# A change to a kernel

A Trainium2 kernel in raw Bass. Each change is traced through the code before it is run; then its result is given, and at the end why.

## The inputs

The reference program's inputs, by name, type and shape:

~~~text
x: float32 [4, 256, 128]
ctx_1024: float32 [4, 64, 128]
condB_tau: float32 [4]
fside_BxS2_0: float32 [4, 64]
L0_xcond_Wq: float32 [128, 128]
L0_xcond_bq: float32 [128]
L0_xcond_Wk: float32 [128, 128]
L0_xcond_bk: float32 [128]
L0_xcond_Wv: float32 [128, 128]
L0_xcond_bv: float32 [128]
L0_xcond_Wo: float32 [128, 128]
L0_xcond_bo: float32 [128]
L0_ffn_gate_w: float32 [128, 16]
L0_ffn_gate_b: float32 [16]
L0_ffn_shared_wg: float32 [128, 64]
L0_ffn_shared_wu: float32 [128, 64]
L0_ffn_shared_wd: float32 [64, 128]
L0_ffn_experts_wg: float32 [16, 128, 64]
L0_ffn_experts_wu: float32 [16, 128, 64]
L0_ffn_experts_wd: float32 [16, 64, 128]
L1_xcond_Wq: float32 [128, 128]
L1_xcond_bq: float32 [128]
L1_xcond_Wk: float32 [128, 128]
L1_xcond_bk: float32 [128]
L1_xcond_Wv: float32 [128, 128]
L1_xcond_bv: float32 [128]
L1_xcond_Wo: float32 [128, 128]
L1_xcond_bo: float32 [128]
L1_ffn_router_w: float32 [8, 128]
L1_ffn_w1: float32 [8, 128, 512]
L1_ffn_b1: float32 [8, 512]
L1_ffn_w2: float32 [8, 512, 128]
L1_ffn_b2: float32 [8, 128]
~~~

## The kernel

This version passes the check below. Parts that the changes do not touch are left out, as marked.

~~~python
from contextlib import ExitStack
import concourse.bass as bass
import numpy as np
from concourse import mybir
# ... lines 5 to 10 stand in the diff
P = 128
B, S, D = 4, 256, 128
S2 = 64
H, DK = 16, 8
NL = 2
NH = 2
BH = B // NH
QT = S // P
TH = BH * QT
TOK = TH * P
NP = H // 2
PR = 2 * DK
PARTS = 3
KSTK = 6 * PR
KROWS = KSTK + PARTS
QPART = (0, 0, 0, 1, 1, 2)
KPART = (0, 1, 2, 0, 1, 0)
E0, I0 = 16, 64
NC0 = E0 * I0 // P
E1, HID = 8, 512
NJ = HID // P
CAP = max(1, int(S * 2.0 / E1) + 1)
SLOTS = E1 * CAP
NM = 5
MS = SLOTS // NM
assert MS * NM == SLOTS and MS <= P
EPS = 1e-5
ISQ = float(1.0 / np.sqrt(np.float32(DK)))
ATT_G = (0, 1, 4, 5)
C_BQ, C_BK, C_B1, C_B2, C_GW, C_RW = 0, 2, 4, 4 + E1 * NJ, 4 + E1 * NJ + E1, 4 + E1 * NJ + E1 + E0
C_N = C_RW + E1
R_BV, R_BO, R_GB, R_TAU = 0, 2 * D, 4 * D, 4 * D + E0
# ... lines 43 to 49 stand in the diff
    out_tiles = out.rearrange("b (q p) d -> (b q) p d", p=P)
    with ExitStack() as ctx:
        def sb(name, shape, dt=F32):
            return ctx.enter_context(nc.sbuf_tensor(name, shape, dt))
        def sem(name):
            return ctx.enter_context(nc.semaphore(name))
        wT_sb = sb("wT_sb", [P, NL, 4, D])
        ctx_sb = sb("ctx_sb", [P, B, 2, S2])
# ... lines 58 to 64 stand in the diff
        w1_sb = sb("w1_sb", [P, E1, HID])
        w2_sb = sb("w2_sb", [P, E1, NJ, D])
        ident = fc[:, F_ID:F_ID + P]
        mask2 = fc[:, F_MASK:F_MASK + 2]
# ... lines 69 to 76 stand in the diff
        xnT = [sb(f"xnT{h}", [P, TOK]) for h in range(NH)]
        bn6 = sb("bn6", [P, TH, 6])
# ... lines 79 to 85 stand in the diff
        tau_s = sb("tau_s", [P, B])
        k32 = sb("k32", [P, B, S2])
        k_part = sb("k_part", [P, PARTS, B, S2], BF16)
        k_rest = sb("k_rest", [P, B, S2])
        k_masked = [sb(f"k_masked{l}", [P, PARTS, B, 2, S2], BF16) for l in range(NL)]
        k_stack = [sb(f"k_stack{l}", [KROWS, NP, B, 2 * S2], BF16) for l in range(NL)]
        v_blk = [sb(f"v_blk{l}", [P, B, NP, 2, DK + 1]) for l in range(NL)]
        dl32 = sb("dl32", [1, B, S2])
        dl_rest = sb("dl_rest", [1, B, S2])
        dl_parts = sb("dl_parts", [1, PARTS, B, 2, S2], BF16)
        negmax = sb("negmax", [P, TH, H])
        nm_parts = [sb(f"nm_parts{i}", [P, QT, PARTS, H], BF16) for i in range(BH)]
        nm_rest = sb("nm_rest", [P, QT, H])
        nmT = [sb(f"nmT{i}", [PARTS * H, S], BF16) for i in range(BH)]
        probs_sb = sb("probs_sb", [P, BH, NP, S])
        probs = [probs_sb[:, i] for i in range(BH)]
        rsum = sb("rsum", [P, TH, H])
        att = sb("att", [P, TH, H, DK])
        attT = sb("attT", [P, TOK])
# ... lines 105 to 116 left out
        wgt_parts = sb("wgt_parts", [P, TH, PARTS, E0], BF16)
        wgtT = sb("wgtT", [PARTS * E0, TOK], BF16)
        sg = [sb(f"sg{i}", [P, TOK]) for i in range(2)]
        hid0 = [sb(f"hid0{h}", [P, NC0 + 1, TOK]) for h in range(NH)]
# ... lines 121 to 125 left out
        score = [sb(f"score{h}", [P, QT, BH, E1]) for h in range(NH)]
# ... lines 127 to 132 left out
        ones_s = sb("ones_s", [BH * E1, S])
        slot_n = sb("slot_n", [BH * E1, S])
        slot = sb("slot", [BH * E1, S])
        slotT = sb("slotT", [P, QT, BH, E1])
# ... lines 137 to 142 stand in the diff
        xsel = free1[:, W1H:W1H + W1X].rearrange("p (e b c) -> p e b c", e=E1, b=BH)
        yT = free1[:, W1H + W1X:W1H + 2 * W1X].rearrange("p (b e c) -> p b e c", b=BH, e=E1)
        free2 = probs_sb[0:MS].rearrange("p i j s -> p (i j s)")
        gatedT = free2[:, 0:TH * NM * P].rearrange("m (i s) -> m i s", s=P)
        y = free2[:, TH * NM * P:TH * NM * P + BH * NM * D].rearrange("m (i d) -> m i d", d=D)
# ... lines 148 to 154 stand in the diff
        ld_wT = [sem(f"ld_wT{l}") for l in range(NL)]
# ... lines 156 to 162 stand in the diff
        ld_w1 = sem("ld_w1")
        ld_w2 = sem("ld_w2")
        q_hi_ready = sem("q_hi_ready")
        q_mid_ready = sem("q_mid_ready")
        q_lo_ready = sem("q_lo_ready")
        q_out = [sem(f"q_out{c}") for c in range(PARTS)]
        q_stacked = [sem(f"q_stacked{h}") for h in range(NH)]
        k_parts_ready = sem("k_parts_ready")
# ... lines 171 to 176 stand in the diff
        xn_ready = sem("xn_ready")
        xb_ready = sem("xb_ready")
        xT_done = sem("xT_done")
        xnT_ready = sem("xnT_ready")
        x_ready = sem("x_ready")
        fill_done = sem("fill_done")
# ... lines 183 to 238 left out
        def _(sp):
            def load_x(h):
                sp.dma_start(xs[h][:], x_tiles[TH * h:TH * h + TH].rearrange("t p d -> p t d")).then_inc(ld_x[h], 16)
            load_x(0)
# ... lines 243 to 251 stand in the diff
                    sp.dma_start(k_scratch[l, c], k_masked[l][:, c].rearrange("p b e k -> p (b e k)")).then_inc(k_out[c], 16)
                for c in range(PARTS):
                    sp.wait_ge(k_out[c], 16 * (l + 1))
                    src = k_scratch[l, c].rearrange("(j r) n -> r j n", r=PR)
                    for i in range(len(KPART)):
                        if KPART[i] == c:
                            dst = k_stack[l][PR * i:PR * (i + 1)].rearrange("r j b n -> r j (b n)")
                            sp.dma_start(dst, src).then_inc(k_stacked[l], 16)
            def q_bounce(a):
                h = a % NH
                for c, ready in enumerate((q_hi_ready, q_mid_ready, q_lo_ready)):
                    sp.wait_ge(ready, a + 1)
                    sp.dma_start(q_scratch[h, c], q_parts[h][:, c, :]).then_inc(q_out[c], 16)
                for c in range(PARTS):
                    sp.wait_ge(q_out[c], 16 * (a + 1))
                    src = q_scratch[h, c].rearrange("(j r) n -> r j n", r=PR)
# ... lines 268 to 282 stand in the diff
            for n in range(NH * TH):
                sp.wait_ge(out_ready, n + 1)
                sp.dma_start(out_tiles[n], xb[n // TH][:, n % TH, :]).then_inc(stored, 16)
            sp.wait_ge(stored, 16 * NH * TH)
        @block.gpsimd
        def _(pool):
            steps = [0]
            def link(ins):
# ... lines 291 to 305 stand in the diff
            pool.tensor_copy(dl_parts[:, 0, :, 1, :], dl_parts[:, 0, :, 0, :])
            link(pool.tensor_tensor(dl_rest[:], dl32[:], dl_parts[:, 0, :, 0, :], ALU.subtract))
            link(pool.tensor_copy(dl_parts[:, 1, :, 0, :], dl_rest[:]))
            pool.tensor_copy(dl_parts[:, 1, :, 1, :], dl_parts[:, 1, :, 0, :])
# ... lines 310 to 332 stand in the diff
                pool.wait_ge(onehot_ready, f + 1)
                if f:
                    pool.wait_ge(gatedT_done, 5 * f)
# ... lines 336 to 356 stand in the diff
            def q_hi(a):
                l, h = a // NH, a % NH
                act.wait_ge(q_done, a + 1)
# ... lines 360 to 363 left out
            def nmT_copy(a, bl):
                act.wait_ge(nmT_done, BH * a + bl + 1)
                act.activation(nmT[bl][:], ps7b[0:PARTS * H, 0:S], ACT.Copy).then_inc(nmT_ready, 1)
            def softmax_exp(a, bl):
                if a:
                    act.wait_ge(av_done, TH * (a - 1) + QT * (bl + 1))
                for n in range(NP // 2):
                    act.wait_ge(s2_done, (NP // 2) * (BH * a + bl) + n + 1)
# ... lines 372 to 374 left out
            def attT_copy(a):
                act.wait_ge(attT_done, a + 1)
                act.activation(attT[:], ps[:, 6, :], ACT.Copy).then_inc(attT_ready, 1)
# ... lines 378 to 380 left out
            def wgtT_copy(f):
                act.wait_ge(wgtT_done, f + 1)
                act.activation(wgtT[:], ps7b[0:PARTS * E0, 0:TOK], ACT.Copy).then_inc(wgtT_ready, 1)
            def silu(n):
                c = (NC0, *range(NC0))[n % (NC0 + 1)]
                m = I0 if c == NC0 else P
                act.wait_ge(up0_done, n + 1)
                f, i = divmod(n - 2, NC0 + 1)
                if n > 2:
                    act.wait_ge(hid0_ready, NC0 * f + i)
# ... lines 391 to 394 left out
            def gelu(f, e):
                u = e % 2
                act.wait_ge(up1_done, E1 * f + e + 1)
                for j in range(NJ):
                    src = ps[:, 2 * u + j // 2, (j % 2) * BH * CAP:(j % 2 + 1) * BH * CAP]
                    ins = act.activation(hid1[u][:, j, :], src, ACT.Gelu,
                                         bias=cols_sb[:, C_B1 + NJ * e + j:C_B1 + NJ * e + j + 1])
                ins.then_inc(hid1_ready, 1)
            def gatedT_copy(f, n):
                act.wait_ge(gatedT_done, 5 * f + n + 1)
                act.activation(gatedT[:, 4 * n:4 * n + 4, :], ps[0:MS, 6 + n % 2, :].rearrange("m (i s) -> m i s", i=4),
                               ACT.Copy).then_inc(gatedT_ready, 1)
            def xsel_copy(f):
                for bl in range(BH):
                    for k in range(2):
                        act.wait_ge(gather_done, 2 * (BH * f + bl) + k + 1)
                        src = ps[:, 2 * bl + k, 0:4 * CAP].rearrange("p (e c) -> p e c", e=4)
                        ins = act.activation(xsel[:, 4 * k:4 * k + 4, bl, :], src, ACT.Copy)
                    ins.then_inc(xsel_ready, 1)
            def attention(a, before_exp=(), hook=(), hook_late=()):
                for step in before_exp:
                    step()
                nmT_copy(a, 0)
                softmax_exp(a, 0)
                nmT_copy(a, 1)
                for step in hook:
                    step()
                softmax_exp(a, 1)
                for step in hook_late:
                    step()
# ... lines 425 to 430 left out
                        step()
            xnT_copy(0)
# ... lines 433 to 439 stand in the diff
            silu(0)
            attT_copy(1)
            wgtT_copy(0)
            for n in range(1, NC0 + 1):
# ... lines 444 to 447 left out
            silu(NC0 + 1)
            wgtT_copy(1)
            for n in range(1, NC0 + 1):
                silu(NC0 + 1 + n)
# ... lines 452 to 454 left out
            attention(2, hook_late=[lambda: xnT_copy(5), lambda: q_hi(3)])
            attention(3, before_exp=[lambda: attT_copy(2)], hook_late=[lambda: xnT_copy(6), lambda: router_exp(0)])
# ... lines 457 to 462 left out
        def _(dve):
# ... lines 464 to 469 left out
            def link(ins):
                mark(ins)
                settle()
            def stats(g):
                h = g % NH
                if g < NH:
                    dve.wait_ge(ld_x[h], 16)
                else:
                    dve.wait_ge(x_ready, g - 1)
                if g:
                    dve.wait_ge(stats_ready, g)
                for t in range(TH):
                    mark(dve.bn_stats(bn6[:, t, :], xs[h][:, t, :]))
                settle()
# ... lines 484 to 489 stand in the diff
                    dve.wait_ge(ld_rows, 16)
                    dve.wait_ge(ld_cols, 16)
                    dve.wait_ge(ld_fc, 16)
                    link(dve.tensor_scalar(tau_s[:], rows_sb[:, R_TAU:R_TAU + B], ISQ, None, ALU.mult))
                if l:
                    dve.wait_ge(k_parts_ready, PARTS * l)
                for b in range(B):
                    ins = dve.tensor_scalar(k32[:, b, :], ps[:, 4, b * S2:(b + 1) * S2],
                                            cols_sb[:, C_BK + l:C_BK + l + 1], tau_s[:, b:b + 1], ALU.add, ALU.mult)
                    if b == B - 1:
# ... lines 500 to 505 left out
                for c in range(PARTS):
                    link(dve.tensor_copy(k_part[:, c], rest[:]))
                    for e in range(2):
                        ins = dve.tensor_scalar(k_masked[l][:, c, :, e, :], k_part[:, c], mask2[:, e:e + 1], None, ALU.mult)
                    ins.then_inc(k_parts_ready, 1)
                    if c < PARTS - 1:
                        link(dve.tensor_tensor(k_rest[:], rest[:], k_part[:, c], ALU.subtract))
                        rest = k_rest
            def v_prep(l):
                dve.wait_ge(kv_done, 2 * l + 2)
                dve.wait_ge(fill_done, l + 1)
                v_ps = ps[:, 5, :].rearrange("p (b j e d) -> p b j e d", b=B, j=NP, e=2)
                bv = rows_sb[:, R_BV + l * D:R_BV + (l + 1) * D].rearrange("p (j e d) -> p j e d", j=NP, e=2)
                for e in range(2):
                    r = slice(S2 * e, S2 * (e + 1))
                    ins = dve.tensor_tensor(v_blk[l][r, :, :, e, 0:DK], v_ps[r, :, :, e, :],
                                            bv[r, :, e, :][:, None, :, :].broadcast_to([S2, B, NP, DK]), ALU.add)
                    ins.then_inc(v_ready, 1)
            def q_split(a):
                l, h = a // NH, a % NH
# ... lines 526 to 528 left out
                dve.scalar_tensor_tensor(q_rest[:], ps[:, 7, :], cols_sb[:, C_BQ + l:C_BQ + l + 1], q_parts[h][:, 0, :],
                                         ALU.add, ALU.subtract).then_inc(q_rest_ready, 1)
# ... lines 531 to 533 left out
                dve.tensor_tensor(q_parts[h][:, 2, :], q_rest[:], q_parts[h][:, 1, :], ALU.subtract).then_inc(q_lo_ready, 1)
            def score_max(t_all):
# ... lines 536 to 538 left out
                dve.tensor_reduce(negmax[:, t, :], ps[:, 2 * u:2 * u + 2, :].rearrange("p n (e k) -> p (n e) k", k=S2),
                                  AX.X, ALU.max, negate=True).then_inc(max_ready, 1)
            def max_parts(a, bl):
                nm = negmax[:, QT * bl:QT * bl + QT, :]
                dve.wait_ge(max_ready, TH * a + QT * (bl + 1))
                parts = nm_parts[bl]
# ... lines 545 to 547 left out
                link(dve.tensor_tensor(nm_rest[:], nm, parts[:, :, 0, :], ALU.subtract))
                link(dve.tensor_copy(parts[:, :, 1, :], nm_rest[:]))
                dve.tensor_tensor(parts[:, :, 2, :], nm_rest[:], parts[:, :, 1, :], ALU.subtract).then_inc(nm_ready, 1)
            def normalise_att(t_all):
# ... lines 552 to 554 left out
                av = ps[:, 2 * u + t // 2, 0:H * (DK + 1)].rearrange("p (e d) -> p e d", d=DK + 1)
                if t_all >= TH:
                    dve.wait_ge(att_ready, t_all - TH + 1)
                link(dve.reciprocal(rsum[:, t], av[:, :, DK]))
                dve.tensor_tensor(att[:, t], av[:, :, 0:DK], rsum[:, t][:, :, None].broadcast_to([P, H, DK]),
                                  ALU.mult).then_inc(att_ready, 1)
            def residual(g):
                h = g % NH
                if g in ATT_G:
                    dve.wait_ge(wo_done, ATT_G.index(g) + 1)
                else:
                    dve.wait_ge(down0_done, g - 1)
                dve.wait_ge(xb_ready, g + 1)
                dve.tensor_tensor(xs[h][:], ps[:, 6, :].rearrange("p (t d) -> p t d", t=TH), xb[h][:],
                                  ALU.add).then_inc(x_ready, 1)
            def gate_logits(f):
                dve.wait_ge(gate_done, f + 1)
                gb = rows_sb[:, R_GB:R_GB + E0][:, None, :].broadcast_to([P, TH, E0])
                dve.tensor_tensor(lg[:], ps[:, 7, 0:TH * E0].rearrange("p (t e) -> p t e", t=TH), gb,
                                  ALU.add).then_inc(gate_lg, 1)
            def route(f):
# ... lines 576 to 578 left out
                link(dve.tensor_scalar(sig[:], th[:], 0.5, 0.5, ALU.mult, ALU.add))
# ... lines 580 to 591 left out
                link(dve.tensor_tensor(wgt[:], pick[:, :, 0, :], pick[:, :, 1, :], ALU.add))
                link(dve.tensor_copy(wgt_parts[:, :, 0, :], wgt[:]))
                link(dve.tensor_tensor(wgt_rest[:], wgt[:], wgt_parts[:, :, 0, :], ALU.subtract))
                link(dve.tensor_copy(wgt_parts[:, :, 1, :], wgt_rest[:]))
                dve.tensor_tensor(wgt_parts[:, :, 2, :], wgt_rest[:], wgt_parts[:, :, 1, :],
                                  ALU.subtract).then_inc(wgt_ready, 1)
            def hidden0(n):
                f, i = divmod(n, NC0 + 1)
                c = (NC0, *range(NC0))[i]
                u = n % 2
                dve.wait_ge(silu_ready, n + 1)
                if c == NC0:
                    dve.tensor_tensor(hid0[f][0:I0, c, :], sg[u][0:I0, :], ps[0:I0, 2 * u + 1, :],
                                      ALU.mult).then_inc(gu_ready, 1)
                    return
                dve.tensor_tensor(sg[u][:], sg[u][:], ps[:, 2 * u + 1, :], ALU.mult).then_inc(gu_ready, 1)
                dve.wait_ge(wb_done, NC0 * f + c + 1)
                dve.wait_ge(gu_ready, n + 1)
                dve.tensor_tensor(hid0[f][:, c, :], sg[u][:], ps[:, 4 + c % 2, :], ALU.mult).then_inc(hid0_ready, 1)
            def router_softmax(f):
# ... lines 612 to 616 left out
                dve.tensor_tensor(rdif[:], r, rmax[:][:, :, None].broadcast_to([P, TH, E1]),
                                  ALU.subtract).then_inc(rdif_ready, 1)
            def router_scores(f):
# ... lines 620 to 622 left out
                link(dve.tensor_reduce(rtot[:], rexp[:], AX.X, ALU.add))
                link(dve.reciprocal(rrec[:], rtot[:]))
                dve.tensor_tensor(score[f][:].rearrange("p q b e -> p b q e"),
                                  rexp[:].rearrange("p (b q) e -> p b q e", b=BH),
                                  rrec[:].rearrange("p (b q) -> p b q", b=BH)[:, :, :, None].broadcast_to([P, BH, QT, E1]),
                                  ALU.mult).then_inc(score_ready, 1)
            def choose(f):
# ... lines 630 to 635 left out
                for _ in range(CAP // 8):
# ... lines 637 to 644 left out
                link(dve.scalar_tensor_tensor(chosen[:], work[:], -1.0, chosen[:], ALU.is_equal, ALU.add))
                link(dve.tensor_tensor_scan(slot_n[:], ones_s[:], chosen[:], 0.0, ALU.mult, ALU.add))
                dve.tensor_tensor(slot[:], slot_n[:], chosen[:], ALU.mult).then_inc(slot_ready, 1)
            def make_onehot(f):
# ... lines 649 to 653 left out
                dve.tensor_tensor(onehot[f][:].rearrange("p q b e c -> p (q b e) c"),
                                  iota_slot[:, None, :].broadcast_to([P, TH * E1, CAP]),
                                  slotT[:].rearrange("p q b e -> p (q b e)")[:, :, None].broadcast_to([P, TH * E1, CAP]),
                                  ALU.is_equal).then_inc(onehot_ready, 1)
            def y_bias(f, e):
# ... lines 659 to 661 left out
                src = ps[:, 4 + e % 2, 0:BH * CAP].rearrange("p (b c) -> p b c", b=BH)
                dve.tensor_scalar(yT[:, :, e, :], src, cols_sb[:, C_B2 + e:C_B2 + e + 1], None,
                                  ALU.add).then_inc(yT_ready, 1)
            def y_copy(f):
                for u, n in ((0, 8), (1, 2)):
                    dve.wait_ge(yTT_done, 2 * f + u + 1)
                    src = ps[0:MS, 2 * u:2 * u + 2, :].rearrange("m n (i d) -> m (n i) d", d=D)[:, 0:n, :]
                    dve.tensor_copy(y[:, 8 * u:8 * u + n, :], src).then_inc(y_ready, 1)
            def finish(f):
                for t in range(TH):
                    dve.wait_ge(scatter_done, TH * f + t + 1)
                    dve.tensor_tensor(xb[f][:, t, :], ps[:, 4 + t, 0:D], xs[f][:, t, :], ALU.add).then_inc(out_ready, 1)
            def attention(a, after_scores=(), before_values=(), after_values=()):
                for bl in range(BH):
                    for qt in range(QT):
                        score_max(TH * a + QT * bl + qt)
                    max_parts(a, bl)
                for step in after_scores:
                    step()
                for t in range(2):
                    normalise_att(TH * a + t)
                for step in before_values:
                    step()
                for t in range(2, TH):
                    normalise_att(TH * a + t)
# ... lines 687 to 703 stand in the diff
                hidden0(n)
                if n == 4:
                    gate_logits(1)
                    route(1)
# ... lines 708 to 725 stand in the diff
                y_bias(0, e)
                if e == 1:
                    router_softmax(1)
# ... lines 729 to 740 left out
        def _(pe):
# ... lines 742 to 746 left out
            def turn_x(g):
                h = g % NH
                claim(B7, xnT_ready, g + 1)
                if g == 0:
                    pe.wait_ge(ld_fc, 16)
                for t in range(TH):
                    pe.wait_ge(xn_ready, TH * g + t + 1)
                    ins = pe.transpose(ps[:, 7, t * P:(t + 1) * P], xn[h][:, t, :], ident)
                ins.then_inc(xT_done, 1)
            def project_q(a):
                l, h = a // NH, a % NH
                claim(B7, q_rest_ready, a + 1)
                if h == 0:
                    pe.wait_ge(ld_wT[l], 16)
                pe.matmul(ps[:, 7, :], wT_sb[:, l, 0, :], xnT[h][:], start=True, stop=True).then_inc(q_done, 1)
            def project_kv(l):
                if l == 0:
                    pe.wait_ge(ld_ctx, 32)
                    pe.wait_ge(ld_wT[0], 16)
                else:
                    pe.wait_ge(ld_wT[1], 16)
                claim(B4, k32_ready, l + 1)
                pe.matmul(ps[:, 4, 0:B * S2].rearrange("p (b k) -> p b k", b=B), wT_sb[:, l, 1, :], ctx_sb[:, :, 0, :],
                          start=True, stop=True).then_inc(kv_done, 1)
                claim(B5, v_ready, 2 * (l + 1))
                for b in range(B):
                    ins = pe.matmul(ps[:, 5, b * D:(b + 1) * D], ctx_sb[:, b].rearrange("d e k -> d (e k)"), wT_sb[:, l, 2, :], start=True, stop=True)
                ins.then_inc(kv_done, 1)
            def scores(a, t):
                l, h, b = a // NH, a % NH, BH * (a % NH) + t // QT
                u = t % 2
# ... lines 778 to 783 stand in the diff
                    ins = pe.matmul(ps[:, 2 * u + j // 4, (j % 4) * P:(j % 4 + 1) * P],
                                    q_stack[h][:, j, t * P:(t + 1) * P], k_stack[l][:, j, b, :], start=True, stop=True)
                ins.then_inc(s1_done, 1)
            def turn_max(a, bl):
# ... lines 788 to 797 stand in the diff
                claim(B4 + n % 2, probs_ready, (NP // 2) * (BH * a + bl) + n + 1)
                if n == 0:
                    pe.wait_ge(nmT_ready, BH * a + bl + 1)
                for i in range(2):
                    j = 2 * n + i
                    dst = ps[:, 4 + n % 2, i * S:(i + 1) * S]
                    pe.matmul(dst, k_stack[l][:, j, b, :], q_stack[h][:, j, bl * S:(bl + 1) * S], start=True, stop=False)
                    ins = pe.matmul(dst, sel[:, j, :], nmT[bl][:], start=False, stop=True)
                ins.then_inc(s2_done, 1)
            def values(a, t):
                l, b, bl, qt = a // NH, BH * (a % NH) + t // QT, t // QT, t % QT
                u = t % 2
                claim(B01 + u, att_ready, TH * a + t + 1)
                if t == 0 and a % NH == 0:
                    pe.wait_ge(v_ready, 2 * (l + 1))
                if qt == 0:
                    pe.wait_ge(probs_ready, (NP // 2) * (BH * a + bl + 1))
                for j in range(NP):
                    ins = pe.matmul(ps[:, 2 * u + t // 2, j * 2 * (DK + 1):(j + 1) * 2 * (DK + 1)],
                                    probs[bl][:, j, qt * P:(qt + 1) * P],
                                    v_blk[l][:, b, j].rearrange("p e d -> p (e d)"), start=True, stop=True)
                ins.then_inc(av_done, 1)
            def project_out(a):
                l = a // NH
                claim(B6, attT_ready, a + 1)
                pe.wait_ge(att_ready, TH * (a + 1))
                for t in range(TH):
                    ins = pe.transpose(ps[:, 6, t * P:(t + 1) * P], att[:, t].rearrange("p e d -> p (e d)"), ident)
                ins.then_inc(attT_done, 1)
                claim(B6, x_ready, ATT_G[a] + 1)
                for t in range(TH):
                    ins = pe.matmul(ps[:, 6, t * D:(t + 1) * D], attT[:, t * P:(t + 1) * P], wT_sb[:, l, 3, :],
                                    start=True, stop=True)
                ins.then_inc(wo_done, 1)
            def attention(a, after_scores=(), before_values=()):
                for t in range(TH):
                    scores(a, t)
                for step in after_scores:
                    step()
                turn_max(a, 0)
                for n in range(4):
                    scores_T(a, 0, n)
                turn_max(a, 1)
                values(a, 0)
                scores_T(a, 1, 0)
                scores_T(a, 1, 1)
                values(a, 1)
                scores_T(a, 1, 2)
                scores_T(a, 1, 3)
                for step in before_values:
                    step()
                values(a, 2)
                values(a, 3)
# ... lines 851 to 855 left out
                ins.then_inc(gate_done, 1)
            def turn_weights(f):
                pe.wait_ge(wgt_ready, f + 1)
# ... lines 859 to 865 stand in the diff
                c = (NC0, *range(NC0))[i]
                u = n % 2
                m = I0 if c == NC0 else P
                e = slice(2 * c, 2 * c + m // I0)
                if n == 0:
                    pe.wait_ge(ld_gu, 32)
                claim(B01 + u, gu_ready, n + 1)
                for k, w in enumerate((wg_sb, wu_sb)):
# ... lines 874 to 876 left out
                if c < NC0:
                    claim(B4 + c % 2, hid0_ready, NC0 * f + c + 1)
                    if c == 0:
                        pe.wait_ge(wgtT_ready, f + 1)
                    pe.matmul(ps[:, 4 + c % 2, :], sel[:, c, :], wgtT[:], start=True, stop=True).then_inc(wb_done, 1)
            def down0(f):
                claim(B6, x_ready, NH + f + 1)
                if f == 0:
                    pe.wait_ge(ld_down, 32)
                pe.wait_ge(gu_ready, (NC0 + 1) * (f + 1))
                pe.wait_ge(hid0_ready, NC0 * (f + 1))
                for t in range(TH):
                    for c in range(NC0 + 1):
                        k = I0 if c == NC0 else P
                        ins = pe.matmul(ps[:, 6, t * D:(t + 1) * D], hid0[f][0:k, c, t * P:(t + 1) * P], wd_sb[0:k, c, :],
                                        start=(c == 0), stop=(c == NC0))
# ... lines 893 to 899 left out
            def turn_scores(f):
                pe.wait_ge(score_ready, f + 1)
                claim(B7, sT_ready, f + 1)
                for qt in range(QT):
                    ins = pe.transpose(ps[0:BH * E1, 7, qt * P:(qt + 1) * P],
                                       score[f][:, qt].rearrange("p b e -> p (b e)"), ident)
                ins.then_inc(scoreT_done, 1)
            def turn_slots(f):
                pe.wait_ge(slot_ready, f + 1)
                claim(B7, slotT_ready, f + 1)
                for qt in range(QT):
                    ins = pe.transpose(ps[:, 7, qt * BH * E1:(qt + 1) * BH * E1], slot[:, qt * P:(qt + 1) * P],
                                       ident[0:BH * E1, 0:BH * E1])
                ins.then_inc(slotT_done, 1)
            def gather(f):
                pe.wait_ge(onehot_ready, f + 1)
                for bl in range(BH):
                    claim(B01 + bl, xsel_ready, BH * f + bl + 1)
                    for k in range(2):
                        for qt in range(QT):
                            ins = pe.matmul(ps[:, 2 * bl + k, 0:4 * CAP], xn[f][:, QT * bl + qt, :],
                                            onehot[f][:, qt, bl, 4 * k:4 * k + 4].rearrange("p e c -> p (e c)"),
                                            start=(qt == 0), stop=(qt == QT - 1))
                        ins.then_inc(gather_done, 1)
            def turn_gated(f):
                pe.wait_ge(gated_ready, f + 1)
                for n in range(5):
                    claim(B6 + n % 2, gatedT_ready, 5 * f + n + 1)
                    for i in range(4 * n, 4 * n + 4):
                        t, m = divmod(i, NM)
                        src = gated[:, t % QT, t // QT].rearrange("p e c -> p (e c)")[:, m * MS:(m + 1) * MS]
                        ins = pe.transpose(ps[0:MS, 6 + n % 2, (i % 4) * P:(i % 4 + 1) * P], src, ident)
# ... lines 932 to 954 left out
            def experts1(f, hooks):
# ... lines 956 to 965 left out
                for u, n in ((0, 8), (1, 2)):
                    claim(B01 + u, y_ready, 2 * f + u + 1)
                    for i in range(8 * u, 8 * u + n):
                        bl, m = divmod(i, NM)
                        src = yT[:, bl].rearrange("p e c -> p (e c)")[:, m * MS:(m + 1) * MS]
                        ins = pe.transpose(ps[0:MS, i // 4, (i % 4) * D:(i % 4 + 1) * D], src, ident)
# ... lines 972 to 986 left out
            attention(0)
            attention(1, after_scores=[lambda: project_out(0)], before_values=[lambda: turn_x(2), lambda: gate(0)])
# ... lines 989 to 992 left out
            for n in range(1, NC0 + 1):
# ... lines 994 to 997 left out
            up0(NC0 + 1)
            turn_weights(1)
            down0(0)
            for n in range(1, NC0 + 1):
                up0(NC0 + 1 + n)
# ... lines 1003 to 1006 left out
            attention(2, before_values=[lambda: turn_x(5), lambda: project_q(3)])
            attention(3, after_scores=[lambda: project_out(2)], before_values=[lambda: turn_x(6), lambda: router(0)])
            project_out(3)
            turn_scores(0)
            turn_slots(0)
            experts1(0, {1: [lambda: turn_x(7), lambda: router(1)], 2: [lambda: turn_scores(1)],
# ... lines 1013 to 1019 stand in the diff
    f[:, F_MASK + 1] = (np.arange(P) // DK) % 2 == 1
# ... lines 1021 to 1032 stand in the diff
           L0_ffn_experts_wg, L0_ffn_experts_wu, L0_ffn_experts_wd,
           L1_xcond_Wq, L1_xcond_bq, L1_xcond_Wk, L1_xcond_bk, L1_xcond_Wv, L1_xcond_bv, L1_xcond_Wo, L1_xcond_bo,
           L1_ffn_router_w, L1_ffn_w1, L1_ffn_b1, L1_ffn_w2, L1_ffn_b2):
# ... lines 1036 to 1042 stand in the diff
        "ctxT": a(np.asarray(ctx_1024).reshape(B * S2, D).T),
        "wT": a(np.stack([np.stack([np.asarray(w).T for w in l], 1) for l in ws], 1)),
        "cols": a(np.concatenate([
            np.stack([L0_xcond_bq, L1_xcond_bq, L0_xcond_bk, L1_xcond_bk], 1),
            np.asarray(L1_ffn_b1).reshape(E1 * NJ, P).T, np.asarray(L1_ffn_b2).T,
            np.asarray(L0_ffn_gate_w), np.asarray(L1_ffn_router_w).T], 1)),
        "rows": a(np.concatenate([L0_xcond_bv, L1_xcond_bv, L0_xcond_bo, L1_xcond_bo, L0_ffn_gate_b, condB_tau])),
        "delta": a(fside_BxS2_0),
        "wg": a(np.concatenate([L0_ffn_experts_wg, np.asarray(L0_ffn_shared_wg)[None]]).transpose(1, 0, 2)),
        "wu": a(np.concatenate([L0_ffn_experts_wu, np.asarray(L0_ffn_shared_wu)[None]]).transpose(1, 0, 2)),
        "wd": a(np.asarray(L0_ffn_experts_wd).reshape(NC0, P, D).transpose(1, 0, 2)),
        "wds": a(L0_ffn_shared_wd),
# ... lines 1055 to 1061 stand in the diff
            for n, v in arrays.items()]
    args.append(nc.dram_tensor("out_x", (B, S, D), F32, kind="ExternalOutput").ap())
    build(nc, *args)
    r = _run(nc, [{f"in_{n}": v for n, v in arrays.items()}], core_ids=[0])
    return r.results[0]["out_x"]
~~~

## The check

Each version is built for the chip and then run in the instruction-level simulator with its race detector on. The run must end, and the outputs must be finite and agree with the reference within bounds. A version can fail by a data race, a semaphore race, a deadlock, NaN or inf, wrong values, a read of memory that it has not written, or a refusal by the build. The simulator fills memory that was never written with NaN and refuses most reads of bytes that still belong to an earlier tile.

## Change 1, to the kernel above

~~~diff
--- before.py
+++ after.py
@@ -5,6 +5,7 @@
 F32 = mybir.dt.float32
 BF16 = mybir.dt.bfloat16
 U32 = mybir.dt.uint32
+I32 = mybir.dt.int32
 ALU = mybir.AluOpType
 ACT = mybir.ActivationFunctionType
 AX = mybir.AxisListType
@@ -43,7 +44,7 @@
 R_N = R_TAU + B
 F_ID, F_MASK, F_SLOT, F_E0, F_S = 0, P, P + 2, P + 2 + CAP, P + 2 + CAP + E0
 F_N = F_S + S
-def build(nc, x, ctxT, wT, cols, rows, delta, wg, wu, wd, wds, w1, w2, fconst, bconst, out):
+def build(nc, x, ctxT, wT, cols, rows, delta, wg, wu, wd, wds, w1, w2, fconst, selection, out):
     q_scratch = nc.dram_tensor("q_scratch", [NH, PARTS, P, TOK], BF16, kind="Internal").ap()
     k_scratch = nc.dram_tensor("k_scratch", [NL, PARTS, P, B * 2 * S2], BF16, kind="Internal").ap()
     x_tiles = x.rearrange("b (q p) d -> (b q) p d", p=P)
@@ -58,7 +59,9 @@
         cols_sb = sb("cols_sb", [P, C_N])
         rows_sb = sb("rows_sb", [P, R_N])
         fc = sb("fc", [P, F_N])
-        bc = sb("bc", [P, P + NP * P], BF16)
+        ident_b = sb("ident_b", [P, P], BF16)
+        sel_b = sb("sel_b", [PARTS * H, NP * P], BF16)
+        ones_b = sb("ones_b", [PARTS, TOK], BF16)
         wg_sb = sb("wg_sb", [P, E0 + 1, I0])
         wu_sb = sb("wu_sb", [P, E0 + 1, I0])
         wd_sb = sb("wd_sb", [P, NC0 + 1, D])
@@ -69,8 +72,7 @@
         iota_slot = fc[:, F_SLOT:F_SLOT + CAP]
         iota_e0 = fc[:, F_E0:F_E0 + E0]
         iota_s = fc[0:2 * E1, F_S:F_S + S]
-        ident_b = bc[:, 0:P]
-        sel = bc[0:PARTS * H, P:].rearrange("r (j c) -> r j c", j=NP)
+        sel = sel_b[:].rearrange("r (j c) -> r j c", j=NP)
         xs = [sb(f"xs{h}", [P, TH, D]) for h in range(NH)]
         xn = [sb(f"xn{h}", [P, TH, D]) for h in range(NH)]
         xb = [sb(f"xb{h}", [P, TH, D]) for h in range(NH)]
@@ -79,7 +81,7 @@
         mv = [sb(f"mv{h}", [P, TH, 2]) for h in range(NH)]
         veps = sb("veps", [P, TH])
         rstd = sb("rstd", [P, TH])
-        mhalf = sb("mhalf", [P, TH])
+        rstd_t = sb("rstd_t", [P, TH])
         q_rest = sb("q_rest", [P, TOK])
         q_parts = [sb(f"q_parts{h}", [P, PARTS, TOK], BF16) for h in range(NH)]
         q_stack = [sb(f"q_stack{h}", [KROWS, NP, TOK], BF16) for h in range(NH)]
@@ -137,6 +139,7 @@
         W1H, W1X = QT * BH * SLOTS, BH * SLOTS
         free0 = hid0[0][:].rearrange("p c s -> p (c s)")
         free1 = hid0[1][:].rearrange("p c s -> p (c s)")
+        sel32 = free0[0:PARTS * H, 0:NP * P]
         onehot = [free0[:, h * W1H:(h + 1) * W1H].rearrange("p (q b e c) -> p q b e c", q=QT, b=BH, e=E1)
                   for h in range(NH)]
         gated = free1[:, 0:W1H].rearrange("p (q b e c) -> p q b e c", q=QT, b=BH, e=E1)
@@ -148,7 +151,6 @@
         free3 = wg_sb[:].rearrange("p e i -> p (e i)")
         hid1 = [free3[:, i * NJ * BH * CAP:(i + 1) * NJ * BH * CAP].rearrange("p (j c) -> p j c", j=NJ) for i in range(2)]
         ps = ctx.enter_context(nc.psum_tensor("ps", [P, 8, 512], F32))
-        ps6b = ps[:, 6, :].bitcast(BF16)
         ps7b = ps[:, 7, :].bitcast(BF16)
         ld_x = [sem(f"ld_x{h}") for h in range(NH)]
         ld_ctx = sem("ld_ctx")
@@ -156,7 +158,7 @@
         ld_cols = sem("ld_cols")
         ld_rows = sem("ld_rows")
         ld_fc = sem("ld_fc")
-        ld_bc = sem("ld_bc")
+        ld_sel = sem("ld_sel")
         ld_delta = sem("ld_delta")
         ld_gu = sem("ld_gu")
         ld_down = sem("ld_down")
@@ -171,6 +173,9 @@
         k_out = [sem(f"k_out{c}") for c in range(PARTS)]
         k_stacked = [sem(f"k_stacked{l}") for l in range(NL)]
         delta_ready = sem("delta_ready")
+        ones_ready = sem("ones_ready")
+        ones_stacked = sem("ones_stacked")
+        bf16_ready = sem("bf16_ready")
         dve_step = sem("dve_step")
         pool_step = sem("pool_step")
         stats_ready = sem("stats_ready")
@@ -243,9 +248,8 @@
             for e in range(2):
                 sp.dma_start(ctx_sb[:, :, e, :], ctxT.rearrange("d (b k) -> d b k", b=B)).then_inc(ld_ctx, 16)
             sp.dma_start(fc[:], fconst).then_inc(ld_fc, 16)
-            sp.dma_start(dl32[:], delta.rearrange("b k -> (b k)").rearrange("(a b k) -> a b k", a=1, b=B)).then_inc(ld_delta, 16)
             load_x(1)
-            sp.dma_start(bc[:], bconst).then_inc(ld_bc, 16)
+            sp.dma_start(sel32, selection).then_inc(ld_sel, 16)
             def k_bounce(l):
                 for c in range(PARTS):
                     sp.wait_ge(k_parts_ready, PARTS * l + c + 1)
@@ -268,15 +272,23 @@
                     for i in range(len(QPART)):
                         if QPART[i] == c:
                             sp.dma_start(q_stack[h][PR * i:PR * (i + 1)], src).then_inc(q_stacked[h], 16)
-            sp.wait_ge(delta_ready, 1)
-            for l in range(NL):
+            def ones_rows(h):
+                src = ones_b[:, None, :].broadcast_to([PARTS, NP, TOK])
+                sp.dma_start(q_stack[h][KSTK:KROWS], src).then_inc(ones_stacked, 16)
+            def delta_rows(l):
                 for c in range(PARTS):
                     src = dl_parts[0:1, c].rearrange("a b e k -> a (b e k)")[:, None, :].broadcast_to([1, NP, B * 2 * S2])
                     dst = k_stack[l][KSTK + c:KSTK + c + 1].rearrange("r j b n -> r j (b n)")
                     sp.dma_start(dst, src).then_inc(k_stacked[l], 16)
+            sp.wait_ge(ones_ready, 1)
+            ones_rows(0)
+            sp.wait_ge(delta_ready, 1)
+            delta_rows(0)
             k_bounce(0)
             q_bounce(0)
+            ones_rows(1)
             q_bounce(1)
+            delta_rows(1)
             k_bounce(1)
             q_bounce(2)
             q_bounce(3)
@@ -291,15 +303,9 @@
                 steps[0] += 1
                 ins.then_inc(pool_step, 1)
                 pool.wait_ge(pool_step, steps[0])
-            link(pool.memset(mhalf[:], -0.5))
-            for h in range(NH):
-                link(pool.memset(q_stack[h][KSTK:KROWS], 1.0))
-            link(pool.memset(ones_s[:], 1.0))
-            for l in range(NL):
-                link(pool.memset(v_blk[l][:], 0.0))
-                link(pool.memset(v_blk[l][0:S2, :, :, 0, DK:DK + 1], 1.0))
-                pool.memset(v_blk[l][S2:2 * S2, :, :, 1, DK:DK + 1], 1.0).then_inc(fill_done, 1)
-                pool.wait_ge(fill_done, l + 1)
+            pool.dma_start(dl32[:], delta.rearrange("b k -> (b k)").rearrange("(a b k) -> a b k", a=1, b=B)).then_inc(ld_delta, 16)
+            pool.memset(ones_b[:], 1.0).then_inc(ones_ready, 1)
+            pool.wait_ge(ones_ready, 1)
             pool.wait_ge(ld_delta, 16)
             link(pool.tensor_scalar(dl32[:], dl32[:], ISQ, None, ALU.mult))
             link(pool.tensor_copy(dl_parts[:, 0, :, 0, :], dl32[:]))
@@ -310,23 +316,24 @@
             link(pool.tensor_tensor(dl_rest[:], dl_rest[:], dl_parts[:, 1, :, 0, :], ALU.subtract))
             pool.tensor_copy(dl_parts[:, 2, :, 0, :], dl_rest[:])
             pool.tensor_copy(dl_parts[:, 2, :, 1, :], dl_rest[:]).then_inc(delta_ready, 1)
-            def normalise(g):
+            link(pool.memset(ones_s[:], 1.0))
+            for l in range(NL):
+                link(pool.memset(v_blk[l][:], 0.0))
+                link(pool.memset(v_blk[l][0:S2, :, :, 0, DK:DK + 1], 1.0))
+                pool.memset(v_blk[l][S2:2 * S2, :, :, 1, DK:DK + 1], 1.0).then_inc(fill_done, 1)
+                pool.wait_ge(fill_done, l + 1)
+            def residual_base(g):
                 h = g % NH
-                pool.wait_ge(stats_ready, g + 1)
-                if g:
-                    pool.wait_ge(xn_ready, TH * g)
-                link(pool.tensor_scalar(veps[:], mv[h][:, :, 1], EPS, None, ALU.add))
-                link(pool.tensor_tensor(rstd[:], veps[:], mhalf[:], ALU.pow))
-                for t in range(TH):
-                    pool.tensor_scalar(xn[h][:, t, :], xs[h][:, t, :], mv[h][:, t, 0:1], rstd[:, t:t + 1],
-                                       ALU.subtract, ALU.mult).then_inc(xn_ready, 1)
                 if g in ATT_G:
                     l = ATT_G.index(g) // NH
                     bo = rows_sb[:, R_BO + l * D:R_BO + (l + 1) * D][:, None, :].broadcast_to([P, TH, D])
-                    if g == 0:
+                    if g < NH:
+                        pool.wait_ge(ld_x[h], 16)
                         pool.wait_ge(ld_rows, 16)
+                    else:
+                        pool.wait_ge(x_ready, g - 1)
                     pool.tensor_tensor(xb[h][:], xs[h][:], bo, ALU.add).then_inc(xb_ready, 1)
-                elif g < 4:
+                elif g < 6:
                     pool.wait_ge(xn_ready, TH * (g + 1))
                     pool.tensor_tensor(xb[h][:], xs[h][:], xn[h][:], ALU.add).then_inc(xb_ready, 1)
             def gate_onehot(f):
@@ -336,21 +343,15 @@
                 sc = score[f][:].rearrange("p q b e -> p (q b e)")[:, :, None].broadcast_to([P, TH * E1, CAP])
                 pool.tensor_tensor(gated[:].rearrange("p q b e c -> p (q b e) c"),
                                    onehot[f][:].rearrange("p q b e c -> p (q b e) c"), sc, ALU.mult).then_inc(gated_ready, 1)
-            for g in range(7):
-                normalise(g)
+            for g in range(6):
+                residual_base(g)
             gate_onehot(0)
-            normalise(7)
             gate_onehot(1)
         @block.scalar
         def _(act):
             act.dma_start(wT_sb[:, 0], wT[:, 0]).then_inc(ld_wT[0], 16)
             act.dma_start(cols_sb[:], cols).then_inc(ld_cols, 16)
             act.dma_start(rows_sb[:], rows.partition_broadcast(P)).then_inc(ld_rows, 16)
-            act.dma_start(wT_sb[:, 1], wT[:, 1]).then_inc(ld_wT[1], 16)
-            act.dma_start(wg_sb[:], wg).then_inc(ld_gu, 16)
-            act.dma_start(wu_sb[:], wu).then_inc(ld_gu, 16)
-            act.dma_start(wd_sb[:, 0:NC0], wd).then_inc(ld_down, 16)
-            act.dma_start(wd_sb[0:I0, NC0], wds).then_inc(ld_down, 16)
             def xnT_copy(g):
                 act.wait_ge(xT_done, g + 1)
                 act.activation(xnT[g % NH][:], ps[:, 7, :], ACT.Copy).then_inc(xnT_ready, 1)
@@ -433,7 +434,16 @@
             q_hi(0)
             xnT_copy(1)
             q_hi(1)
+            act.dma_start(wT_sb[:, 1], wT[:, 1]).then_inc(ld_wT[1], 16)
+            act.dma_start(wg_sb[:], wg).then_inc(ld_gu, 16)
+            act.dma_start(wu_sb[:], wu).then_inc(ld_gu, 16)
+            act.wait_ge(ld_sel, 16)
+            act.activation(sel_b[:], sel32, ACT.Copy).then_inc(bf16_ready, 1)
+            act.wait_ge(ld_fc, 16)
+            act.activation(ident_b[:], ident, ACT.Copy).then_inc(bf16_ready, 1)
             attention(0)
+            act.dma_start(wd_sb[:, 0:NC0], wd).then_inc(ld_down, 16)
+            act.dma_start(wd_sb[0:I0, NC0], wds).then_inc(ld_down, 16)
             act.dma_start(w1_sb[:], w1).then_inc(ld_w1, 16)
             act.dma_start(w2_sb[:], w2).then_inc(ld_w2, 16)
             attention(1, before_exp=[lambda: attT_copy(0)], hook_late=[lambda: xnT_copy(2), lambda: gate_tanh(0)])
@@ -484,6 +494,21 @@
                 for t in range(TH):
                     ins = dve.bn_aggr(mv[h][:, t, :], bn6[:, t, :])
                 ins.then_inc(stats_ready, 1)
+            def normalise(g):
+                h = g % NH
+                dve.wait_ge(stats_ready, g + 1)
+                if g:
+                    dve.wait_ge(xn_ready, TH * g)
+                link(dve.tensor_scalar(veps[:], mv[h][:, :, 1], EPS, None, ALU.add))
+                link(dve.tensor_scalar(rstd_t[:].bitcast(I32), veps[:].bitcast(I32), 1, None, ALU.arith_shift_right))
+                link(dve.tensor_scalar(rstd[:].bitcast(I32), rstd_t[:].bitcast(I32), -1.0, float(0x5F3759DF), ALU.mult, ALU.add))
+                for _ in range(3):
+                    link(dve.scalar_tensor_tensor(rstd_t[:], rstd[:], -0.5, veps[:], ALU.mult, ALU.mult))
+                    link(dve.tensor_tensor(rstd_t[:], rstd_t[:], rstd[:], ALU.mult))
+                    link(dve.scalar_tensor_tensor(rstd[:], rstd_t[:], 1.5, rstd[:], ALU.add, ALU.mult))
+                for t in range(TH):
+                    dve.tensor_scalar(xn[h][:, t, :], xs[h][:, t, :], mv[h][:, t, 0:1], rstd[:, t:t + 1],
+                                      ALU.subtract, ALU.mult).then_inc(xn_ready, 1)
             def k_prep(l):
                 dve.wait_ge(kv_done, 2 * l + 1)
                 if l == 0:
@@ -687,17 +712,20 @@
                 for step in after_values:
                     step()
             stats(0)
+            normalise(0)
             k_prep(0)
-            v_prep(0)
             q_split(0)
             stats(1)
+            normalise(1)
+            v_prep(0)
             q_split(1)
             attention(0)
-            attention(1, after_scores=[lambda: residual(0), lambda: stats(2)], before_values=[lambda: gate_logits(0)])
+            attention(1, after_scores=[lambda: residual(0), lambda: stats(2), lambda: normalise(2)], before_values=[lambda: gate_logits(0)])
             route(0)
             hidden0(0)
             residual(1)
             stats(3)
+            normalise(3)
             k_prep(1)
             v_prep(1)
             for n in range(1, NC0 + 1):
@@ -708,18 +736,21 @@
             hidden0(NC0 + 1)
             residual(2)
             stats(4)
+            normalise(4)
             for n in range(1, NC0 + 1):
                 hidden0(NC0 + 1 + n)
                 if n == 5:
                     q_split(2)
             residual(3)
             stats(5)
+            normalise(5)
             attention(2, before_values=[lambda: q_split(3)])
-            attention(3, after_scores=[lambda: residual(4), lambda: stats(6)],
+            attention(3, after_scores=[lambda: residual(4), lambda: stats(6), lambda: normalise(6)],
                       before_values=[lambda: router_softmax(0)])
             router_scores(0)
             residual(5)
             stats(7)
+            normalise(7)
             choose(0)
             make_onehot(0)
             for e in range(E1):
@@ -778,6 +809,8 @@
                 claim(B01 + u, max_ready, TH * a + t + 1)
                 if t == 0:
                     pe.wait_ge(q_stacked[h], 16 * 6 * (l + 1))
+                    if l == 0:
+                        pe.wait_ge(ones_stacked, 16 * (h + 1))
                     if h == 0:
                         pe.wait_ge(k_stacked[l], 16 * (6 + PARTS))
                 for j in range(NP):
@@ -788,10 +821,10 @@
                 claim(B7, nmT_ready, BH * a + bl + 1)
                 pe.wait_ge(nm_ready, BH * a + bl + 1)
                 if a == 0 and bl == 0:
-                    pe.wait_ge(ld_bc, 16)
+                    pe.wait_ge(bf16_ready, 2)
                 for qt in range(QT):
                     ins = pe.transpose(ps7b[0:PARTS * H, qt * P:(qt + 1) * P],
-                                       nm_parts[bl][:, qt].rearrange("p c e -> p (c e)"), ident_b)
+                                       nm_parts[bl][:, qt].rearrange("p c e -> p (c e)"), ident_b[:])
                 ins.then_inc(nmT_done, 1)
             def scores_T(a, bl, n):
                 l, h, b = a // NH, a % NH, BH * (a % NH) + bl
@@ -859,7 +892,7 @@
                 claim(B7, wgtT_ready, f + 1)
                 for t in range(TH):
                     ins = pe.transpose(ps7b[0:PARTS * E0, t * P:(t + 1) * P],
-                                       wgt_parts[:, t].rearrange("p c e -> p (c e)"), ident_b)
+                                       wgt_parts[:, t].rearrange("p c e -> p (c e)"), ident_b[:])
                 ins.then_inc(wgtT_done, 1)
             def up0(n):
                 f, i = divmod(n, NC0 + 1)
@@ -1013,7 +1046,6 @@
                          5: [lambda: turn_slots(1)]})
             experts1(1, {})
 def host_constants():
-    import ml_dtypes
     f = np.zeros((P, F_N), np.float32)
     f[:, F_ID:F_ID + P] = np.eye(P)
     f[:, F_MASK] = (np.arange(P) // DK) % 2 == 0
@@ -1021,12 +1053,11 @@
     f[:, F_SLOT:F_SLOT + CAP] = np.arange(1, CAP + 1)
     f[:, F_E0:F_E0 + E0] = np.arange(E0)
     f[:, F_S:F_S + S] = np.arange(S)
-    b = np.zeros((P, P + NP * P), np.float32)
-    b[:, 0:P] = np.eye(P)
+    b = np.zeros((PARTS * H, NP * P), np.float32)
     for r in range(PARTS * H):
         j, e = divmod(r % H, 2)
-        b[r, P + j * P + e * S2:P + j * P + (e + 1) * S2] = 1
-    return f, b.astype(ml_dtypes.bfloat16)
+        b[r, j * P + e * S2:j * P + (e + 1) * S2] = 1
+    return f, b
 def kernel(x, ctx_1024, condB_tau, fside_BxS2_0,
            L0_xcond_Wq, L0_xcond_bq, L0_xcond_Wk, L0_xcond_bk, L0_xcond_Wv, L0_xcond_bv, L0_xcond_Wo, L0_xcond_bo,
            L0_ffn_gate_w, L0_ffn_gate_b, L0_ffn_shared_wg, L0_ffn_shared_wu, L0_ffn_shared_wd,
@@ -1036,7 +1067,7 @@
     import concourse.bacc as _bacc
     from concourse.bass_utils import run_bass_kernel_spmd as _run
     a = np.ascontiguousarray
-    fconst, bconst = host_constants()
+    fconst, selection = host_constants()
     ws = [[L0_xcond_Wq, L0_xcond_Wk, L0_xcond_Wv, L0_xcond_Wo], [L1_xcond_Wq, L1_xcond_Wk, L1_xcond_Wv, L1_xcond_Wo]]
     arrays = {
         "x": a(x),
@@ -1055,7 +1086,7 @@
         "w1": a(np.asarray(L1_ffn_w1).transpose(1, 0, 2)),
         "w2": a(np.asarray(L1_ffn_w2).reshape(E1, NJ, P, D).transpose(2, 0, 1, 3)),
         "fconst": fconst,
-        "bconst": bconst,
+        "selection": selection,
     }
     nc = _bacc.Bacc("TRN2", target_bir_lowering=False, num_devices=1)
     args = [nc.dram_tensor(f"in_{n}", v.shape, mybir.dt.from_np(v.dtype), kind="ExternalInput").ap()
~~~

### Trace

1. The diff, hunk by hunk.
 - I32 is added; `bconst` becomes `selection`.
 - `bc` splits into `ident_b` and `sel_b`, and `ones_b` is new; `sel` is a view of `sel_b`.
 - `mhalf` becomes `rstd_t`.
 - `sel32` is a view of `hid0[0]`; `ps6b` goes.
 - Semaphores: `ld_bc` becomes `ld_sel`; `ones_ready`, `ones_stacked`, `bf16_ready` are new.
 - SP: the delta load leaves, `sel32` is loaded, and `ones_rows(h)` and `delta_rows(l)` are interleaved with the bounces.
 - Pool: the delta load arrives, `ones_b` is filled, the other fills move later, and `normalise` becomes `residual_base`.
 - ACT: weight loads move later; two bf16 copies are added.
 - DVE: `normalise` with an integer-seeded Newton root; `v_prep(0)` moves.
 - PE: a wait on `ones_stacked` in `scores`, and `bf16_ready` in `turn_max`.
 - Host: `selection` is float32 [48, 1024].

2. Shapes. `NC0` is 8, so `free0` has 9*512 = 4608 columns. `sel32` takes 48 partitions and 1024 columns, equal to the host array. `ident_b`, `sel_b` and `ones_b` take 256 + 2048 + 1024 bytes per partition against 2304 for `bc`; growth is 1 KiB. `rstd_t` replaces an equal `mhalf`.

3. Does anything read the bf16 constants early, or overwrite `sel32` early? ACT waits `ld_sel` 16, copies, then waits `ld_fc` 16 and copies `ident`; each copy adds 1 to `bf16_ready`. PE waits for 2 before the first `turn_max`. The two increments are the only ones and the wait needs both. `hidden0` first writes `hid0[0]` after `silu_ready`, which follows ACT work later in its queue. Both orders hold.

4. Is the delta path intact? Pool issues the load from its own queue with no cast, waits `ld_delta` 16, then computes in place. SP waits `delta_ready` 1 before `delta_rows(0)`. `k_stacked[l]` receives 3 delta and 6 stack DMAs, 9*16 = 144, and PE waits `16 * (6 + PARTS)` = 144, the full total. Moving `delta_rows(1)` does not change that count.

5. Pool fills. `ones_s` is linked before the first `fill_done`, and `v_prep` on DVE waits `fill_done`, so DVE reads of `ones_s` later are covered. `ones_b` is written, `ones_ready` rises to 1, and SP waits it before reading.

6. DVE `normalise`. The shift runs on int32 bits; the Trainium skill's page on DVE scalar operands says shifts work on raw bits. The seed `-1.0 * t + 0x5F3759DF` runs in fp32 and loses some low bits, leaving a seed error near 3.4 %. Three Newton steps bring it to about 0.17 %, 5e-6, then fp32 rounding. The algebra is `(1.5 - 0.5*v*r*r)*r`, as needed. Each chained step is linked. For g=1 `wait_ge(xn_ready, 4)` covers reads of `rstd` by the previous group; for g=7 the value is 28, which is met by the same engine's earlier work.

7. `residual_base`. For g=0 and 1, Pool waits `ld_x[h]` and, again, `ld_rows`. For g=2, `xn_ready` 12 means group 2 is normalised, and `residual(0)` has finished with `xb[0]`. For g=4, `x_ready` 3 means residuals 0, 1 and 2 are done. For g=5 the value 4 covers `residual(3)`. `residual(5)` waits `xb_ready` 6, which six iterations supply. Could `normalise(4)` overwrite `xn[0]` while Pool reads it for g=2? `residual(2)` waits `xb_ready` 3 first, which closes it.

8. Can the reordering hang? `normalise(0)` precedes `k_prep(0)`, so PE's turn of x is fed. `v_prep(0)` follows `normalise(1)`, and `v_ready` is needed only by `values` and the second `project_kv`. `normalise(2)` sits in `after_scores`, before PE's `turn_x(2)` in `before_values`. PE's start sequence is in left-out lines, so its exact order is not judged. The ACT loads of gate and down weights come before their consumers. No cycle appears.

9. `ones_stacked`. Both calls use one semaphore: `sp.dma_start(q_stack[h][KSTK:KROWS], src).then_inc(ones_stacked, 16)`. PE waits `pe.wait_ge(ones_stacked, 16 * (h + 1))` at l=0: 16 for h=0, 32 for h=1. Can the 16 be met by anything other than `ones_rows(0)`?

10. The SP order is `ones_rows(0)`, wait `delta_ready`, `delta_rows(0)`, `k_bounce(0)`, `q_bounce(0)`, `ones_rows(1)`. The waits between the two ones DMAs are on `delta_ready`, `k_parts_ready`, `k_out`, `q_hi_ready` and its siblings, and `q_out`. None is on `ones_stacked`. SP issues `ones_rows(1)` without having waited for the increment of `ones_rows(0)`. Does PE pass its wait before that issue? PE first waits `q_stacked[0]` 96, whose last DMAs are issued by SP immediately before `ones_rows(1)` with no wait for completion. So nothing places the second DMA after PE's wait.

11. Does sharing SP's queue order the completions? The Trainium skill's DMA page says completion is not FIFO per issuing engine. It also says two in-flight DMAs on one semaphore let a wait for the first be filled by the second's increments. The ones DMA has three destination partitions, so few engines carry it, and the sequencer writes the unused engines' share of the 16 at once: with k=3, 13 arrive immediately. Thirteen from the first and thirteen from the second already exceed 16 with no data landed. PE could then read rows 96 to 98 of `q_stack[0]`, which nothing else writes. The suspicion stands. The h=1 wait of 32 needs both and is sound.

12. Contrast with other shared DMA semaphores: `ld_ctx`, `ld_gu`, `ld_down`, `k_stacked` and `stored` are waited at their total. `k_out` and `q_out` are waited by SP before reuse. `q_stacked[h]` at 96 precedes the l=1 increments, because `q_hi(2)` comes after layer 0's attention. Only `ones_stacked` has an intermediate wait with a second DMA free to be in flight.

13. Weighing: the arithmetic, the aliasing and the counts elsewhere close. What remains is a wait at 16 that two unordered DMAs can meet. The ambiguity is in the order itself, so a detector can see it even if the first transfer finishes long before in time. The data race it allows on `q_stack[0]` is its consequence. A semaphore race is forecast; the main doubt is whether the detector counts two DMAs of one queue as ordered.

Verdict before the run: it fails with a semaphore race (chance of passing: 17 in 100).

### Result

The version failed with a semaphore race.

~~~text
SemaphoreRace: PE (I-1524) waits for semaphore $130 ones_stacked >= 16, which can be met by SP (I-59) (incremented it to 16) and also by SP (I-94) (incremented it to 32): on hardware the wait may pass after either.
~~~

## Trying a fix

Steps 9 to 12 found it: PE (I-1524) waits for `ones_stacked` ($130) at 16, which SP's `ones_rows(0)` (I-59, to 16) or `ones_rows(1)` (I-94, to 32) can supply. Each half needs its own semaphore, so the early prefetch keeps its place.

~~~diff
--- before.py
+++ after.py
@@ -175,5 +175,5 @@
         delta_ready = sem("delta_ready")
         ones_ready = sem("ones_ready")
-        ones_stacked = sem("ones_stacked")
+        ones_stacked = [sem(f"ones_stacked{h}") for h in range(NH)]
         bf16_ready = sem("bf16_ready")
         dve_step = sem("dve_step")
@@ -275,5 +275,5 @@
             def ones_rows(h):
                 src = ones_b[:, None, :].broadcast_to([PARTS, NP, TOK])
-                sp.dma_start(q_stack[h][KSTK:KROWS], src).then_inc(ones_stacked, 16)
+                sp.dma_start(q_stack[h][KSTK:KROWS], src).then_inc(ones_stacked[h], 16)
             def delta_rows(l):
                 for c in range(PARTS):
@@ -811,5 +811,5 @@
                     pe.wait_ge(q_stacked[h], 16 * 6 * (l + 1))
                     if l == 0:
-                        pe.wait_ge(ones_stacked, 16 * (h + 1))
+                        pe.wait_ge(ones_stacked[h], 16)
                     if h == 0:
                         pe.wait_ge(k_stacked[l], 16 * (6 + PARTS))
~~~

Each `ones_stacked[h]` now receives one DMA and reaches exactly 16, so PE's wait at 16 is a wait for the total of that half's transfer. No order of issue changes, so no new deadlock arises, and one more semaphore is needed. The remaining risk is a fault that the first report hid, in the integer-seeded root of `normalise` or in the Pool and DVE reordering, whose counts close in the printed lines. Chance of passing: 83 in 100.

The patched version passed the check.

The run confirms that separate semaphores, with the order of issue unchanged, remove the report; it does not show that stale rows were ever read, and the patched version was not run on a chip. The patch cures the fault: `pe.wait_ge(ones_stacked[h], 16)` can be met by that half's transfer alone. It gives up no overlap and no part of the change, at the price of one more semaphore. The printed lines show no second place to mend.

## Why change 1 failed

The rule that decides the case is in the message: a wait must not be one that either of two unordered increments can meet; the Trainium skill's DMA page advises a semaphore per in-flight slot. Before the change Pool filled these rows with linked memsets, finished before it raised `xn_ready`, which PE's `turn_x` waits for.

Chip harm is unclear. PE first waits for `q_stacked[0]` at 96, met only by six later SP DMAs whose slowest dimension is 16. If those use all 16 engines, the page's strongly ordered increments land after the earlier ones writes on those engines. The page also warns that sharing a queue is no substitute for a semaphore wait.

The trace in hindsight. Steps 9 and 10 decided it, and the message confirms both increments and the wait.

Step 11 overreaches in "PE could then read rows 96 to 98": the figures 3 and 13 follow from the page, but PE has already passed `q_stacked[0]` at 96, and by the page's ordering of increments that likely means the ones rows have landed. Stale data was not shown. Step 13 makes the same leap when it calls a data race on `q_stack[0]` a consequence; the run reported only the semaphore race.

Step 6 says "shifts work on raw bits"; the page's raw-bit list names logical shifts, while the code uses `ALU.arith_shift_right`.

Step 8 is too narrow in saying that `v_ready` is needed only by `values` and the second `project_kv`. The body of `claim` is left out, but `claim(B5, v_ready, 2 * (l + 1))` stands before the matmuls that `v_prep` waits for, so it likely names the release that the next claimant of that bank waits for. After `project_kv(0)` that claimant is likely `scores_T` at `n == 1`. The conclusion holds, because DVE runs `v_prep(0)` before `attention(0)`.

Step 12 places `q_hi(2)` after layer 0's attention; the printed `q_split(2)` on DVE, after `attention(1)`, supports that order. The doubt whether the detector treats two DMAs of one queue as ordered is settled for these two DMAs' increments of one semaphore: it does not.

To carry over. When a change makes two DMAs increment one semaphore and a consumer waits for the first one's share, check whether the second's issue is ordered after that wait, or after the first one's full increment has arrived. Either order is enough. Issue order on one queue did not satisfy the checker here.
